# A change to a kernel

A Trainium2 kernel in Tile for eight cores. Each change is traced through the code before it is run; then its result is given, and at the end why.

## The inputs

From the reference program:

~~~python
kernel_name = 'mk_seq_preln_d1_jaxref_r8_c0f5d7'
_drawn_inputs = setup_float32
def setup_float32(seed: int=0):
    np.random.seed(seed)
    _w = jnp.asarray
    def _L0_attn_setup():
        import jax, jax.numpy as jnp
        import numpy as np
        EPS = 1e-08
        def log_g(x):
            return jnp.where(x >= 0, jnp.log(jax.nn.relu(x) + 0.5 + EPS), -jax.nn.softplus(-x) + EPS)
        key = jax.random.key(0)
        k_x, k_w = jax.random.split(key)
        B, S, D, H = (8, 512, 128, 128)
        x_t = jax.random.normal(k_x, (B, S, D), dtype=jnp.float32)
        std = np.sqrt(2.0 / (5.0 * (3 * H)))
        W = jax.random.normal(k_w, (3 * H, D), dtype=jnp.float32) * std
        return {'x_t': x_t, 'W': W}
    _L0_attn_in = _L0_attn_setup()
    def _L0_ffn_setup():
        import jax, jax.numpy as jnp
        import numpy as np
        B, S, D, E, F = (2, 256, 128, 8, 512)
        key = jax.random.key(0)
        k1, k2, k3, k4 = jax.random.split(key, 4)
        x = jax.random.normal(k1, (B, S, D), dtype=jnp.float32)
        gate_w = jax.random.normal(k2, (E, D), dtype=jnp.float32) * 0.02
        w1 = jax.random.normal(k3, (E, D, F), dtype=jnp.float32) * 0.02
        w2 = jax.random.normal(k4, (E, F, D), dtype=jnp.float32) * 0.02
        return {'x': x, 'gate_w': gate_w, 'w1': w1, 'w2': w2}
    _L0_ffn_in = _L0_ffn_setup()
    _d = {'L0_attn_x_t': _L0_attn_in['x_t'], 'L0_attn_W': _L0_attn_in['W'], 'L0_ffn_gate_w': _L0_ffn_in['gate_w'], 'L0_ffn_w1': _L0_ffn_in['w1'], 'L0_ffn_w2': _L0_ffn_in['w2']}
    _x0 = _d['L0_attn_x_t']
    _d['L0_attn_x_t'] = jax.random.normal(jax.random.fold_in(jax.random.key(0), 1), (16, 256, 128), dtype=_x0.dtype)
    del _x0
    return _d
def setup_float32(seed=0):
    import zlib
    import numpy as np
    out = dict(_drawn_inputs(seed))
    spreads = {}
    factors = {}
    for name, (base, spread) in spreads.items():
        noise = np.random.default_rng([zlib.crc32(name.encode()), seed]).standard_normal(out[name].shape)
        drawn = base * np.exp(spread * noise) if base else spread * noise
        out[name] = jnp.asarray(drawn.astype(out[name].dtype))
    for name, factor in factors.items():
        out[name] = (out[name] * factor).astype(out[name].dtype)
    return out
def setup_inputs():
    return {k: jnp.asarray(v).astype(jnp.bfloat16) for k, v in setup_float32(0).items()}
~~~

## The kernel

This version passes the check below.

~~~python
import concourse.bass as bass
from concourse import mybir
from concourse.libnrt import PhysicalAddress
from concourse.replica_groups import get_dma_mask_from_physical, logical_to_physical_core_id
AF = mybir.ActivationFunctionType
OP = mybir.AluOpType
AX = mybir.AxisListType
BF = mybir.dt.bfloat16
F16 = mybir.dt.float16
F32 = mybir.dt.float32
F32R = mybir.dt.float32r
U32 = mybir.dt.uint32
I32 = mybir.dt.int32
ET = mybir.EngineType
B, S, D, E, F = 16, 256, 128, 8, 512
T = 4
C = 64
NS = E * C
NX = D + E + 1
LN_EPS = 1e-05
EPS = 1e-08
def mask_to_root(arm, r):
    base = arm.logical - arm.logical % 8
    node = arm.node_id_4
    return get_dma_mask_from_physical(logical_to_physical_core_id(base + r, node), logical_to_physical_core_id(base, node))
def input_shard_spec():
    return {"L0_attn_x_t": (("core_a", "core_b", "hbm"), None, None)}
def kernel(tc, ins, outs):
    nc = tc.nc
    out = outs[0]
    x_in = ins["L0_attn_x_t"]
    w_in = ins["L0_attn_W"]
    gw_in = ins["L0_ffn_gate_w"]
    w1_in = ins["L0_ffn_w1"]
    w2_in = ins["L0_ffn_w2"]
    with (
        tc.sbuf_pool(name="const", bufs=1) as cp,
        tc.sbuf_pool(name="work", bufs=8) as wp,
        tc.tile_pool(name="psa", bufs=3, space=bass.MemoryType.PSUM) as psa,
        tc.tile_pool(name="psb", bufs=2, space=bass.MemoryType.PSUM) as psb,
        tc.tile_pool(name="psr", bufs=1, space=bass.MemoryType.PSUM) as psr,
        tc.tile_pool(name="psx", bufs=2, space=bass.MemoryType.PSUM) as psx,
    ):
        x = cp.tile([128, 2, 2, D], BF, name="x")
        gw = cp.tile([E, D], BF, name="gw")
        xv = x_in[:, :, :].rearrange("b (p j) d -> b p j d", j=2)
        nc.sync.dma_start(out=x[:, 0], in_=xv[0])
        nc.scalar.dma_start(out=x[:, 1], in_=xv[1])
        wT = cp.tile([128, 3, 128], BF, name="wT")
        nc.sync.dma_start_transpose(out=wT[:].rearrange("d c p -> d (c p)"), in_=w_in[:, :])
        nc.sync.dma_start(out=gw[:], in_=gw_in[:, :])
        w1 = cp.tile([128, E, F], BF, name="w1")
        w2 = cp.tile([128, E, 4, D], BF, name="w2")
        for e, n in ((0, 2), (2, 2), (4, 4)):
            nc.sync.dma_start(out=w1[:, e : e + n], in_=w1_in[e : e + n, :, :].rearrange("e d f -> d e f"))
            nc.sync.dma_start(out=w2[:, e : e + n], in_=w2_in[e : e + n, :, :].rearrange("e (p c) d -> p e c d", c=4))
        eps = cp.tile([128, 1], F32, name="eps")
        mhalf = cp.tile([128, 2], F32, name="mhalf")
        onesb = cp.tile([128, 128], BF, name="onesb")
        many = cp.tile([128, 128], BF, name="many")
        ident = cp.tile([128, 128], BF, name="ident")
        identr = cp.tile([128, 128], F32R, name="identr")
        cent = cp.tile([128, 128], BF, name="cent")
        aug = cp.tile([128, 2, NX], F32R, name="aug")
        tri = cp.tile([128, 128], BF, name="tri")
        iota8 = cp.tile([128, 2, E], F32, name="iota8")
        base = cp.tile([1, 2, E], BF, name="base")
        iotas = cp.tile([128, NS], F16, name="iotas")
        iotap = cp.tile([128, 4], F32, name="iotap")
        every = [cp.tile([128, 8, 2, D], BF, name=f"every{b}") for b in range(2)]
        st = cp.tile([128, 4, 6], F32, name="st")
        mv = cp.tile([128, 4, 2], F32, name="mv")
        sd = cp.tile([128, 4], F32, name="sd")
        rs = cp.tile([128, 4], F32R, name="rs")
        xcT = [cp.tile([128, 2, 128], F32, name=f"xcT{b}") for b in range(2)]
        xrb = cp.tile([128, 4, 128], BF, name="xrb")
        xnT = [cp.tile([128, S], BF, name=f"xnT{b}") for b in range(2)]
        sp = [cp.tile([128, 2, S], F32, name=f"sp{b}") for b in range(2)]
        dd = [cp.tile([128, S], F32, name=f"d{b}") for b in range(2)]
        gsum = cp.tile([E, 1], F32, name="gsum")
        gm = cp.tile([E, 1], F32, name="gm")
        gwc = cp.tile([E, D], F32R, name="gwc")
        xr = cp.tile([128, 4, 128], F32R, name="xr")
        fg = [cp.tile([128, S], F32, name=f"fg{b}") for b in range(2)]
        sh = [cp.tile([128, S], F32, name=f"sh{b}") for b in range(2)]
        gg = [cp.tile([128, S], F32, name=f"gg{b}") for b in range(2)]
        v = [cp.tile([128, S], F32, name=f"v{b}") for b in range(2)]
        hT = [cp.tile([128, S], F32R, name=f"hT{b}") for b in range(2)]
        res = [cp.tile([128, 2, D], BF, name=f"res{b}") for b in range(2)]
        m8 = [cp.tile([128, 2, 8], F32, name=f"m8{b}") for b in range(2)]
        i8 = [cp.tile([128, 2, 8], U32, name=f"i8{b}") for b in range(2)]
        mask = [cp.tile([128, 2, E], BF, name=f"mask{b}") for b in range(2)]
        tie = [cp.tile([128, 2], BF, name=f"tie{b}") for b in range(2)]
        prod = [cp.tile([128, 2, E], F32, name=f"prod{b}") for b in range(2)]
        slot = [cp.tile([128, 2], F32R, name=f"slot{b}") for b in range(2)]
        lg = [cp.tile([128, 2, E + 1], F32, name=f"lg{b}") for b in range(2)]
        sq = cp.tile([128, D], BF, name="sq")
        ss = [cp.tile([128, 2], F32, name=f"ss{b}") for b in range(2)]
        vs = [cp.tile([128, 2], F32, name=f"vs{b}") for b in range(2)]
        rs2 = [cp.tile([128, 2], F32, name=f"rs2{b}") for b in range(2)]
        xc = [cp.tile([128, 2, D], BF, name=f"xc{b}") for b in range(2)]
        P = [cp.tile([128, 2, NS], BF, name=f"P{b}") for b in range(2)]
        xs = [[cp.tile([128, NS // n], BF, name=f"xs{b}{i}") for i in range(n)] for b, n in ((0, 2), (1, 2))]
        srow = [cp.tile([128, S], F16, name=f"srow{b}") for b in range(2)]
        PT = [[cp.tile([128, S], BF, name=f"PT{b}{q}") for q in range(4)] for b in range(2)]
        most = cp.tile([1, 1], I32, name="most")
        warm = cp.tile([128, 1], F32, name="warm")
        def stats(b):
            for j in range(2):
                nc.vector.bn_stats(st[:, 2 * b + j], x[:, b, j])
        def spread(b):
            for j in range(2):
                nc.vector.bn_aggr(mv[:, 2 * b + j], st[:, 2 * b + j])
        def deviation(b):
            bs = slice(2 * b, 2 * b + 2)
            nc.scalar.activation(sd[:, bs], mv[:, bs, 1], AF.Sqrt, bias=eps[:])
        def inverse(b):
            bs = slice(2 * b, 2 * b + 2)
            with nc.allow_low_precision(reason="scale of a bf16 value"):
                nc.vector.reciprocal(rs[:, bs], sd[:, bs])
        def turned(b, px):
            for j in range(2):
                nc.tensor.transpose(px[:, j], x[:, b, j], ident[:])
            nc.scalar.copy(xrb[:, 2 * b : 2 * b + 2], px[:])
        def centred(b, pc):
            nc.tensor.matmul(pc[:], lhsT=cent[:], rhs=xrb[:, 2 * b : 2 * b + 2], start=True, stop=True)
        def spread_inverse(b, pn):
            for j in range(2):
                u = 2 * b + j
                nc.tensor.matmul(pn[:, j], lhsT=rs[:, u : u + 1].to_broadcast([128, 128]), rhs=identr[:], start=True, stop=True)
        def normed(b, pn):
            nc.vector.tensor_tensor(xnT[b][:].rearrange("d (p j) -> d j p", j=2), xcT[b][:], pn[:], op=OP.mult)
        def gates(b):
            g = psa.tile([128, 2, S], F32, tag="pa", name="gfi")
            for c in range(2):
                nc.tensor.matmul(g[:, c], lhsT=wT[:, c], rhs=xnT[b][:], start=True, stop=True)
            nc.scalar.activation(sp[b][:], g[:], AF.Softplus, scale=-1.0)
        def drive(b, gh):
            nc.vector.scalar_tensor_tensor(gg[b][:], gh[b][:], 0.5 + EPS, sh[b][:], op0=OP.add, op1=OP.max)
        def weigh(b, eng):
            eng.scalar_tensor_tensor(v[b][:], fg[b][:], 1.0, gg[b][:], op0=OP.subtract, op1=OP.mult)
        def scan(b):
            nc.vector.tensor_tensor_scan(hT[b][:], fg[b][:], v[b][:], 0.0, op0=OP.mult, op1=OP.add)
        def add_state(b):
            for j in range(2):
                hj = hT[b][:].rearrange("d (p j) -> d j p", j=2)[:, j]
                nc.tensor.matmul(x1[b][:, j], lhsT=hj, rhs=aug[:, 1], start=False, stop=j == 1)
        def logits(b, eng):
            if eng is nc.scalar:
                for j in range(2):
                    eng.copy(lg[b][:, j], x1[b][:, j, D:NX])
            else:
                eng.tensor_copy(lg[b][:], x1[b][:, :, D:NX])
        def peak(b):
            for j in range(2):
                nc.vector.max(m8[b][:, j], lg[b][:, j, 0:E])
        def squares(b, j):
            nc.scalar.activation(sq[:], x1[b][:, j, 0:D], AF.Square, bias=lg[b][:, j, E : E + 1], accum_out=ss[b][:, j : j + 1])
        def variance(b, js, eng):
            eng.tensor_scalar(vs[b][:, js], ss[b][:, js], 1.0 / D, LN_EPS, op0=OP.mult, op1=OP.add)
        def rstd(b, js):
            nc.gpsimd.tensor_tensor(rs2[b][:, js], vs[b][:, js], mhalf[:, js], op=OP.pow)
        def onehot(b):
            nc.vector.tensor_tensor(mask[b][:], lg[b][:, :, 0:E], m8[b][:, :, 0:1].to_broadcast([128, 2, E]), op=OP.is_equal)
        def ties(b):
            nc.vector.tensor_tensor(tie[b][:], m8[b][:, :, 0], m8[b][:, :, 1], op=OP.is_equal)
        t = {}
        def first(b):
            pool, tag = ((psr, "pr"), (psb, "pb"))[b]
            rk = t["rk", b] = pool.tile([128, 4, E], F32, tag=tag, name="rk")
            nc.tensor.matmul(rk[:, 0:2], lhsT=onesb[0:1, :], rhs=base[:], start=True, stop=False)
        def rank(b):
            rk = t["rk", b]
            nc.tensor.matmul(rk[:, 0:2], lhsT=tri[:], rhs=mask[b][:], start=False, stop=False)
            nc.tensor.matmul(rk[:, 1], lhsT=onesb[:], rhs=mask[b][:, 0], start=False, stop=True)
        def counts():
            rk = t["rk", 1]
            for i in range(2):
                for j in range(2):
                    nc.tensor.matmul(rk[:, 2 + i], lhsT=onesb[:], rhs=mask[i][:, j], start=False, stop=False, skip_group_check=True)
            for i in range(2):
                nc.tensor.matmul(rk[:, 2 + i, 0:2], lhsT=many[:], rhs=tie[i][:], start=False, stop=i == 1, skip_group_check=True)
        def centre(b):
            for j in range(2):
                nc.scalar.activation(xc[b][:, j], x1[b][:, j, 0:D], AF.Identity, bias=lg[b][:, j, E : E + 1])
        def pick(b, j):
            with nc.allow_low_precision(reason="the sums are whole numbers below 512"):
                nc.vector.scalar_tensor_tensor(prod[b][:, j], mask[b][:, j], 1.0, t["rk", b][:, j], op0=OP.mult, op1=OP.mult,
                                               accum_out=slot[b][:, j : j + 1])
        def spread_slots(b):
            psl = t["psl", b] = psr.tile([128, 2, 128], F32, tag="pr", name="psl")
            for j in range(2):
                nc.tensor.matmul(psl[:, j], lhsT=slot[b][:, j : j + 1].to_broadcast([128, 128]), rhs=identr[:], start=True, stop=True)
        def slotrow(b, eng):
            if eng is nc.scalar:
                eng.copy(srow[b][:], t["psl", b][:].rearrange("p t q -> p (t q)"))
            else:
                eng.tensor_copy(srow[b][:], t["psl", b][:].rearrange("p t q -> p (t q)"))
        def sortmat(b, j):
            nc.vector.tensor_scalar(P[b][:, j], iotas[:], slot[b][:, j : j + 1].bitcast(F32), rs2[b][:, j : j + 1], op0=OP.is_equal, op1=OP.mult)
        def gather(b, j):
            if j == 0:
                if b == 0:
                    t["xs", b] = [psa.tile([128, NS // 2], F32, tag="pa", name="pxs")[:] for _ in range(2)]
                else:
                    pxs = psb.tile([128, NS], F32, tag="pb", name="pxs")
                    t["xs", b] = [pxs[:, i * 256 : (i + 1) * 256] for i in range(2)]
                    t["xs", b, "all"] = pxs
            if b == 0:
                for i in range(2):
                    nc.tensor.matmul(t["xs", b][i], lhsT=xc[b][:, j], rhs=P[b][:, j, i * 256 : (i + 1) * 256], start=j == 0, stop=j == 1)
            else:
                nc.tensor.matmul(t["xs", b, "all"][:], lhsT=xc[b][:, j], rhs=P[b][:, j], start=j == 0, stop=j == 1)
        def sorted_rows(b, i, eng):
            if eng is nc.scalar:
                eng.copy(xs[b][i][:], t["xs", b][i])
            else:
                eng.tensor_copy(xs[b][i][:], t["xs", b][i])
        def unsortmat(b, q):
            nc.vector.tensor_scalar(PT[b][q][:], srow[b][:], iotap[:, q : q + 1], None, op0=OP.is_equal)
        def up(b, q):
            h = t["h", b, q] = psa.tile([128, 2, 4, C], F32, tag="pa", name="h")
            for k in range(2):
                e = 2 * q + k
                n = E // len(xs[b])
                for c in range(4):
                    nc.tensor.matmul(h[:, k, c], lhsT=w1[:, e, c::4], rhs=xs[b][e // n][:, (e % n) * C : (e % n + 1) * C],
                                     start=True, stop=True)
        def act(b, q):
            g = t["g", b, q] = wp.tile([128, 2, 4, C], BF, name="g")
            nc.scalar.activation(g[:], t["h", b, q][:], AF.Gelu)
        def down(b, q):
            pool, tag = ((psb, "pb"), (psb, "pb"), (psr, "pr"), (psb, "pb"))[q]
            o = t["o", b, q] = pool.tile([128, D], F32, tag=tag, name="o")
            for c in range(4):
                for k in range(2):
                    nc.tensor.matmul(o[k * C : (k + 1) * C], lhsT=t["g", b, q][:, k, c], rhs=w2[:, 2 * q + k, c], start=c == 0, stop=c == 3)
        def outb(b, q):
            ob = t["ob", b, q] = wp.tile([128, D], BF, name="ob")
            nc.vector.tensor_copy(ob[:], t["o", b, q][:])
        def back(b, q):
            for j in range(2):
                nc.tensor.matmul(x1[b][:, j, 0:D], lhsT=PT[b][q][:, j * 128 : (j + 1) * 128], rhs=t["ob", b, q][:],
                                 start=False, stop=q == 3 and j == 1, skip_group_check=True)
        def result(b, eng):
            if eng is nc.scalar:
                eng.copy(res[b][:], x1[b][:, :, 0:D])
            else:
                eng.tensor_copy(res[b][:], x1[b][:, :, 0:D])
        def largest():
            nc.vector.tensor_reduce(most[:], t["rk", 1][0:1, 2:4].rearrange("p b e -> p (b e)"), axis=AX.X, op=OP.max)
        def every_expert():
            xa = cp.tile([128, 4, D], BF, name="xa")
            xaT = cp.tile([128, 4, 128], BF, name="xaT")
            mf = cp.tile([128, 4, E], F32, name="mf")
            acc = cp.tile([128, 4, D], F32, name="acc")
            for b in range(2):
                for j in range(2):
                    u = 2 * b + j
                    nc.tensor.matmul(x1[b][:, j], lhsT=xr[:, u], rhs=aug[:, 0], start=j == 0, stop=False)
                add_state(b)
                nc.vector.tensor_copy(acc[:, 2 * b : 2 * b + 2], x1[b][:, :, 0:D])
                for j in range(2):
                    nc.vector.max_index(i8[b][:, j], m8[b][:, j], lg[b][:, j, 0:E])
                nc.vector.tensor_tensor(mf[:, 2 * b : 2 * b + 2], iota8[:], i8[b][:, :, 0:1].to_broadcast([128, 2, E]), op=OP.is_equal)
                for j in range(2):
                    u = 2 * b + j
                    nc.vector.tensor_scalar(xa[:, u], xc[b][:, j], rs2[b][:, j : j + 1], None, op0=OP.mult)
                    pa = psb.tile([128, 128], BF, tag="pb", name="pa")
                    nc.tensor.transpose(pa[:], xa[:, u], ident[:])
                    nc.vector.tensor_copy(xaT[:, u], pa[:])
            for e in range(E):
                ga = wp.tile([128, 4, 4, 128], BF, name="ga")
                for c in range(4):
                    ha = psa.tile([128, 4, 128], F32, tag="pa", name="ha")
                    nc.tensor.matmul(ha[:], lhsT=w1[:, e, c::4], rhs=xaT[:], start=True, stop=True)
                    nc.scalar.activation(ga[:, c], ha[:], AF.Gelu)
                for u in range(4):
                    oa = psb.tile([128, D], F32, tag="pb", name="oa")
                    for c in range(4):
                        nc.tensor.matmul(oa[:], lhsT=ga[:, c, u], rhs=w2[:, e, c], start=c == 0, stop=c == 3)
                    nc.vector.scalar_tensor_tensor(acc[:, u], oa[:], mf[:, u, e : e + 1], acc[:, u], op0=OP.mult, op1=OP.add)
            for b in range(2):
                nc.gpsimd.tensor_copy(res[b][:], acc[:, 2 * b : 2 * b + 2])
        def warmup(n):
            pw = psr.tile([128, 128], F32, tag="pr", name="pw")
            for _ in range(n):
                nc.tensor.matmul(pw[:], lhsT=cent[:], rhs=cent[:], start=True, stop=True)
        def linger(n):
            pb = psa.tile([128, 256], F32, tag="pa", name="linger")
            for _ in range(n):
                nc.tensor.matmul(pb[:], lhsT=identr[:], rhs=fg[0][:].bitcast(F32R), start=True, stop=True)
        def busy(n, pool=psa, tag="pa"):
            pb = pool.tile([128, 512], F32, tag=tag, name="busy")
            for _ in range(n):
                nc.tensor.matmul(pb[:], lhsT=ident[:], rhs=x[:].rearrange("p b j d -> p (b j d)"), start=True, stop=True)
        with tc.manual_schedule(engines={ET.PE, ET.Activation, ET.DVE, ET.Pool}):
            nc.vector.memset(onesb[:], 1.0)
            nc.vector.memset(eps[:], LN_EPS)
            nc.vector.memset(many[:], 128.0)
            nc.vector.memset(mhalf[:], -0.5)
            for i in range(2):
                nc.vector.memset(aug[:, i, D + E : NX].bitcast(F32), (-1.0 if i == 0 else 1.0) / D)
            nc.gpsimd.affine_select(out=ident[:], in_=onesb[:], compare_op=OP.is_equal, fill=0.0, base=0,
                                    pattern=[[-1, 128]], channel_multiplier=1)
            nc.gpsimd.tensor_scalar(cent[:], ident[:], 1.0 / D, None, op0=OP.subtract)
            nc.gpsimd.tensor_copy(identr[:], ident[:])
            nc.gpsimd.tensor_copy(aug[:, 0, 0:D], ident[:])
            nc.gpsimd.iota(iotas[:], pattern=[[1, NS]], base=0, channel_multiplier=0, allow_small_or_imprecise_dtypes=True)
            nc.gpsimd.iota(iotap[:], pattern=[[2 * C, 4]], base=0, channel_multiplier=1, allow_small_or_imprecise_dtypes=True)
            nc.scalar.activation(warm[:], eps[:], AF.Sqrt)
            px = [psx.tile([128, 2, 128], BF, tag="px", name="pxr") for b in range(2)]
            pc = [psa.tile([128, 2, 128], F32, tag="pa", name="pc") for b in range(2)]
            pn = [psb.tile([128, 2, 128], F32, tag="pb", name="pn") for b in range(2)]
            warmup(8)
            stats(0)
            turned(0, px[0])
            spread(0)
            deviation(0)
            stats(1)
            warmup(2)
            turned(1, px[1])
            spread(1)
            warmup(1)
            centred(0, pc[0])
            warmup(2)
            nc.scalar.copy(xcT[0][:], pc[0][:])
            inverse(0)
            deviation(1)
            centred(1, pc[1])
            spread_inverse(0, pn[0])
            warmup(2)
            inverse(1)
            nc.vector.tensor_copy(xcT[1][:], pc[1][:])
            normed(0, pn[0])
            spread_inverse(1, pn[1])
            normed(1, pn[1])
            gates(0)
            gates(1)
            nc.gpsimd.tensor_copy(xr[:], xrb[:])
            nc.gpsimd.affine_select(out=tri[:], in_=onesb[:], compare_op=OP.is_gt, fill=0.0, base=0,
                                    pattern=[[1, 128]], channel_multiplier=-1)
            nc.gpsimd.iota(base[:], pattern=[[0, 2], [C, E]], base=0, channel_multiplier=0, allow_small_or_imprecise_dtypes=True)
            nc.gpsimd.iota(iota8[:], pattern=[[0, 2], [1, E]], base=0, channel_multiplier=0, allow_small_or_imprecise_dtypes=True)
            for b in range(2):
                nc.gpsimd.memset(every[b][:].bitcast(F32), 0.0)
            nc.vector.tensor_reduce(gsum[:], gw[:], axis=AX.X, op=OP.add)
            nc.vector.tensor_scalar(gm[:], gsum[:], 1.0 / D, None, op0=OP.mult)
            nc.vector.tensor_scalar(gwc[:], gw[:], gm[:], None, op0=OP.subtract)
            gh = [psb.tile([128, S], F32, tag="pb", name="gh") for b in range(2)]
            for b in range(2):
                nc.tensor.matmul(gh[b][:], lhsT=wT[:, 2], rhs=xnT[b][:], start=True, stop=True)
            pg = psr.tile([128, E], F32R, tag="pr", name="pg")
            nc.tensor.transpose(pg[:], gwc[:], identr[0:E, 0:E])
            busy(2)
            nc.vector.tensor_copy(aug[:, 0, D : D + E], pg[:])
            nc.vector.tensor_scalar(aug[:, 1, 0 : D + E], aug[:, 0, 0 : D + E], -1.0, None, op0=OP.mult)
            for b in range(2):
                nc.vector.tensor_tensor(dd[b][:], sp[b][:, 0], sp[b][:, 1], op=OP.subtract)
            x1 = []
            for b in range(2):
                xl = psx.tile([128, 2, NX], F32, tag="px", name="x1")
                for j in range(2):
                    nc.tensor.matmul(xl[:, j], lhsT=xr[:, 2 * b + j], rhs=aug[:, 0], start=j == 0, stop=False)
                x1.append(xl)
            for b in range(2):
                nc.scalar.activation(sh[b][:], gh[b][:], AF.Sigmoid)
            for b in range(2):
                nc.scalar.activation(fg[b][:], dd[b][:], AF.Sigmoid, scale=-1.0)
            nc.scalar.activation(warm[:], mhalf[:, 0:1], AF.Gelu)
            drive(0, gh)
            drive(1, gh)
            weigh(0, nc.vector)
            weigh(1, nc.vector)
            scan(0)
            scan(1)
            linger(10)
            add_state(0)
            add_state(1)
            plan = [
                (19.64, peak, 0), (19.92, onehot, 0), (20.00, variance, 0, slice(0, 1), nc.vector), (20.01, logits, 1, nc.vector),
                (20.23, peak, 1), (20.38, variance, 0, slice(1, 2), nc.vector), (20.40, pick, 0, 0), (20.47, pick, 0, 1),
                (20.55, onehot, 1), (20.70, sortmat, 0, 0), (21.04, pick, 1, 0), (21.05, pick, 1, 1),
                (21.20, sortmat, 0, 1), (21.45, variance, 1, slice(0, 2), nc.vector), (21.50, ties, 0), (21.51, ties, 1),
                (21.80, sortmat, 1, 0), (21.93, sortmat, 1, 1), (23.80, largest),
                (24.30, sorted_rows, 1, 0, nc.vector), (24.31, sorted_rows, 1, 1, nc.vector), (24.45, slotrow, 1, nc.vector),
                (24.50, unsortmat, 0, 0), (24.60, unsortmat, 0, 1), (24.70, unsortmat, 0, 2), (24.80, unsortmat, 0, 3),
                (25.40, outb, 0, 0), (25.50, outb, 0, 1), (25.60, outb, 0, 2), (25.65, outb, 0, 3),
                (25.70, unsortmat, 1, 0), (25.71, unsortmat, 1, 1), (25.72, unsortmat, 1, 2), (25.73, unsortmat, 1, 3),
                (27.40, result, 0, nc.vector), (27.80, outb, 1, 0), (28.00, outb, 1, 1), (28.20, outb, 1, 2), (28.40, outb, 1, 3),
                (19.42, logits, 0, nc.scalar), (19.51, squares, 0, 0), (19.86, squares, 0, 1), (20.28, squares, 1, 0), (20.97, squares, 1, 1),
                (20.62, centre, 0), (21.47, centre, 1),
                (20.20, rstd, 0, slice(0, 1)), (20.70, rstd, 0, slice(1, 2)), (21.50, rstd, 1, slice(0, 2)),
                (22.70, sorted_rows, 0, 0, nc.scalar), (22.71, sorted_rows, 0, 1, nc.scalar), (23.20, slotrow, 0, nc.scalar),
                (23.35, act, 0, 0), (23.60, act, 0, 1), (24.10, act, 0, 2), (24.95, act, 0, 3), (25.10, act, 1, 0),
                (25.20, act, 1, 1), (26.35, act, 1, 2), (26.50, act, 1, 3), (29.50, result, 1, nc.scalar),
                (20.02, first, 0), (20.03, first, 1), (20.15, rank, 0), (20.20, busy, 1), (20.80, rank, 1), (20.90, busy, 1), (20.95, busy, 1), (23.50, counts),
                (21.10, gather, 0, 0), (21.65, gather, 0, 1), (22.05, spread_slots, 0),
                (23.10, up, 0, 0), (23.40, up, 0, 1), (23.60, gather, 1, 0), (23.65, gather, 1, 1), (23.90, up, 0, 2), (24.35, spread_slots, 1),
                (24.40, up, 0, 3), (24.70, up, 1, 0), (24.90, up, 1, 1), (26.30, up, 1, 2),
                (25.30, down, 0, 0), (25.31, down, 0, 1), (25.55, down, 0, 2), (25.62, down, 0, 3), (26.40, up, 1, 3),
                (26.80, back, 0, 0), (26.90, back, 0, 1), (27.00, back, 0, 2), (27.10, back, 0, 3),
                (27.50, down, 1, 0), (27.60, down, 1, 1), (27.90, down, 1, 2), (28.10, down, 1, 3),
                (28.70, back, 1, 0), (28.80, back, 1, 1), (28.90, back, 1, 2), (29.00, back, 1, 3),
            ]
            for _, stage, *args in sorted(plan, key=lambda p: p[0]):
                stage(*args)
            n = nc.values_load(most[0:1, 0:1], engines=[ET.PE, ET.Activation, ET.DVE, ET.Pool], min_val=0, max_val=S + S * 128)
        with tc.If(n > C, preferred_fallthrough_block=False):
            every_expert()
        with tc.collective(replica_groups=[list(range(8))], shared_outs=[every[0][:], every[1][:]], sems=2) as cc:
            sems = cc.sems
            for arm in tc.SwitchCoreId([ET.Pool], n=256):
                me = arm.logical % 8
                if me == 0:
                    total = 0
                    for r in range(1, 8):
                        total += bin(mask_to_root(arm, r)).count("1")
                    cc.wait_entry_barrier(synchronizes=[every[0][:], every[1][:]])
                    for b in range(2):
                        cc.wait_inc(sems[b], total, acquire=[every[b][:]])
                else:
                    root = PhysicalAddress.from_phys(logical_to_physical_core_id(arm.logical - me, arm.node_id_4), node_id=arm.node_id_4)
                    for b in range(2):
                        cc.remote_dma(every[b][:, me], res[b][:], remote_sem=sems[b], pid=root.pnc, routing_id=root.rid,
                                      dma_engine_mask=mask_to_root(arm, me))
        ov = out[:, :, :].rearrange("(r b) (p j) d -> b p r j d", r=8, j=2)
        nc.sync.dma_start(out=ov[0][:, 0], in_=res[0][:])
        nc.scalar.dma_start(out=ov[0][:, 1:4], in_=every[0][:, 1:4])
        nc.scalar.dma_start(out=ov[0][:, 4:8], in_=every[0][:, 4:8])
        nc.scalar.dma_start(out=ov[1][:, 0], in_=res[1][:])
        nc.sync.dma_start(out=ov[1][:, 1:4], in_=every[1][:, 1:4])
        nc.sync.dma_start(out=ov[1][:, 4:8], in_=every[1][:, 4:8])
~~~

## The check

Each version is built for the chip and then run in the instruction-level simulator with its race detector on. The run must end, and the outputs must be finite and agree with the reference within bounds. A version can fail by a data race, a semaphore race, a deadlock, NaN or inf, wrong values, a read of memory that it has not written, or a refusal by the build. The simulator fills memory that was never written with NaN and refuses most reads of bytes that still belong to an earlier tile. Tile gives a tile its slot at its first write; tiles of one tag take their slots in the order in which the code first writes them, while other ready work may be reordered; a deadlock over slots is found when the kernel is built.

## Change 1, to the kernel above

~~~diff
--- before.py
+++ after.py
@@ -36,9 +36,8 @@
     with (
         tc.sbuf_pool(name="const", bufs=1) as cp,
         tc.sbuf_pool(name="work", bufs=8) as wp,
-        tc.tile_pool(name="psa", bufs=3, space=bass.MemoryType.PSUM) as psa,
+        tc.tile_pool(name="psa", bufs=4, space=bass.MemoryType.PSUM) as psa,
         tc.tile_pool(name="psb", bufs=2, space=bass.MemoryType.PSUM) as psb,
-        tc.tile_pool(name="psr", bufs=1, space=bass.MemoryType.PSUM) as psr,
         tc.tile_pool(name="psx", bufs=2, space=bass.MemoryType.PSUM) as psx,
     ):
         x = cp.tile([128, 2, 2, D], BF, name="x")
@@ -57,7 +56,6 @@
         eps = cp.tile([128, 1], F32, name="eps")
         mhalf = cp.tile([128, 2], F32, name="mhalf")
         onesb = cp.tile([128, 128], BF, name="onesb")
-        many = cp.tile([128, 128], BF, name="many")
         ident = cp.tile([128, 128], BF, name="ident")
         identr = cp.tile([128, 128], F32R, name="identr")
         cent = cp.tile([128, 128], BF, name="cent")
@@ -90,7 +88,8 @@
         m8 = [cp.tile([128, 2, 8], F32, name=f"m8{b}") for b in range(2)]
         i8 = [cp.tile([128, 2, 8], U32, name=f"i8{b}") for b in range(2)]
         mask = [cp.tile([128, 2, E], BF, name=f"mask{b}") for b in range(2)]
-        tie = [cp.tile([128, 2], BF, name=f"tie{b}") for b in range(2)]
+        cnt = cp.tile([1, 2, E + 1], F32, name="cnt")
+        total = cp.tile([1, 2], F32, name="total")
         prod = [cp.tile([128, 2, E], F32, name=f"prod{b}") for b in range(2)]
         slot = [cp.tile([128, 2], F32R, name=f"slot{b}") for b in range(2)]
         lg = [cp.tile([128, 2, E + 1], F32, name=f"lg{b}") for b in range(2)]
@@ -162,12 +161,9 @@
             nc.gpsimd.tensor_tensor(rs2[b][:, js], vs[b][:, js], mhalf[:, js], op=OP.pow)
         def onehot(b):
             nc.vector.tensor_tensor(mask[b][:], lg[b][:, :, 0:E], m8[b][:, :, 0:1].to_broadcast([128, 2, E]), op=OP.is_equal)
-        def ties(b):
-            nc.vector.tensor_tensor(tie[b][:], m8[b][:, :, 0], m8[b][:, :, 1], op=OP.is_equal)
         t = {}
         def first(b):
-            pool, tag = ((psr, "pr"), (psb, "pb"))[b]
-            rk = t["rk", b] = pool.tile([128, 4, E], F32, tag=tag, name="rk")
+            rk = t["rk", b] = psb.tile([128, 4, E], F32, tag="pb", name="rk")
             nc.tensor.matmul(rk[:, 0:2], lhsT=onesb[0:1, :], rhs=base[:], start=True, stop=False)
         def rank(b):
             rk = t["rk", b]
@@ -177,9 +173,7 @@
             rk = t["rk", 1]
             for i in range(2):
                 for j in range(2):
-                    nc.tensor.matmul(rk[:, 2 + i], lhsT=onesb[:], rhs=mask[i][:, j], start=False, stop=False, skip_group_check=True)
-            for i in range(2):
-                nc.tensor.matmul(rk[:, 2 + i, 0:2], lhsT=many[:], rhs=tie[i][:], start=False, stop=i == 1, skip_group_check=True)
+                    nc.tensor.matmul(rk[:, 2 + i], lhsT=onesb[:], rhs=mask[i][:, j], start=False, stop=j == 1, skip_group_check=True)
         def centre(b):
             for j in range(2):
                 nc.scalar.activation(xc[b][:, j], x1[b][:, j, 0:D], AF.Identity, bias=lg[b][:, j, E : E + 1])
@@ -188,7 +182,7 @@
                 nc.vector.scalar_tensor_tensor(prod[b][:, j], mask[b][:, j], 1.0, t["rk", b][:, j], op0=OP.mult, op1=OP.mult,
                                                accum_out=slot[b][:, j : j + 1])
         def spread_slots(b):
-            psl = t["psl", b] = psr.tile([128, 2, 128], F32, tag="pr", name="psl")
+            psl = t["psl", b] = psa.tile([128, 2, 128], F32, tag="pa", name="psl")
             for j in range(2):
                 nc.tensor.matmul(psl[:, j], lhsT=slot[b][:, j : j + 1].to_broadcast([128, 128]), rhs=identr[:], start=True, stop=True)
         def slotrow(b, eng):
@@ -230,11 +224,11 @@
             g = t["g", b, q] = wp.tile([128, 2, 4, C], BF, name="g")
             nc.scalar.activation(g[:], t["h", b, q][:], AF.Gelu)
         def down(b, q):
-            pool, tag = ((psb, "pb"), (psb, "pb"), (psr, "pr"), (psb, "pb"))[q]
+            pool, tag = ((psb, "pb"), (psa, "pa"))[(b, q) in ((0, 2), (1, 0), (1, 2))]
             o = t["o", b, q] = pool.tile([128, D], F32, tag=tag, name="o")
             for c in range(4):
                 for k in range(2):
-                    nc.tensor.matmul(o[k * C : (k + 1) * C], lhsT=t["g", b, q][:, k, c], rhs=w2[:, 2 * q + k, c], start=c == 0, stop=c == 3)
+                    nc.tensor.matmul(o[k * C : (k + 1) * C, :], lhsT=t["g", b, q][:, k, c], rhs=w2[:, 2 * q + k, c], start=c == 0, stop=c == 3)
         def outb(b, q):
             ob = t["ob", b, q] = wp.tile([128, D], BF, name="ob")
             nc.vector.tensor_copy(ob[:], t["o", b, q][:])
@@ -247,8 +241,12 @@
                 eng.copy(res[b][:], x1[b][:, :, 0:D])
             else:
                 eng.tensor_copy(res[b][:], x1[b][:, :, 0:D])
+        def counted():
+            for i in range(2):
+                nc.vector.tensor_scalar(cnt[:, i, 0:E], t["rk", 1][0:1, 2 + i], 1.0, None, op0=OP.mult, op1=OP.add, accum_out=total[:, i : i + 1])
         def largest():
-            nc.vector.tensor_reduce(most[:], t["rk", 1][0:1, 2:4].rearrange("p b e -> p (b e)"), axis=AX.X, op=OP.max)
+            nc.vector.tensor_scalar(cnt[:, :, E], total[:], float(C - S), None, op0=OP.add)
+            nc.vector.tensor_reduce(most[:], cnt[:].rearrange("p b e -> p (b e)"), axis=AX.X, op=OP.max)
         def every_expert():
             xa = cp.tile([128, 4, D], BF, name="xa")
             xaT = cp.tile([128, 4, 128], BF, name="xaT")
@@ -283,7 +281,7 @@
             for b in range(2):
                 nc.gpsimd.tensor_copy(res[b][:], acc[:, 2 * b : 2 * b + 2])
         def warmup(n):
-            pw = psr.tile([128, 128], F32, tag="pr", name="pw")
+            pw = psa.tile([128, 128], F32, tag="pa", name="pw")
             for _ in range(n):
                 nc.tensor.matmul(pw[:], lhsT=cent[:], rhs=cent[:], start=True, stop=True)
         def linger(n):
@@ -297,7 +295,6 @@
         with tc.manual_schedule(engines={ET.PE, ET.Activation, ET.DVE, ET.Pool}):
             nc.vector.memset(onesb[:], 1.0)
             nc.vector.memset(eps[:], LN_EPS)
-            nc.vector.memset(many[:], 128.0)
             nc.vector.memset(mhalf[:], -0.5)
             for i in range(2):
                 nc.vector.memset(aug[:, i, D + E : NX].bitcast(F32), (-1.0 if i == 0 else 1.0) / D)
@@ -350,7 +347,7 @@
             gh = [psb.tile([128, S], F32, tag="pb", name="gh") for b in range(2)]
             for b in range(2):
                 nc.tensor.matmul(gh[b][:], lhsT=wT[:, 2], rhs=xnT[b][:], start=True, stop=True)
-            pg = psr.tile([128, E], F32R, tag="pr", name="pg")
+            pg = psa.tile([128, E], F32R, tag="pa", name="pg")
             nc.tensor.transpose(pg[:], gwc[:], identr[0:E, 0:E])
             busy(2)
             nc.vector.tensor_copy(aug[:, 0, D : D + E], pg[:])
@@ -381,31 +378,31 @@
                 (19.64, peak, 0), (19.92, onehot, 0), (20.00, variance, 0, slice(0, 1), nc.vector), (20.01, logits, 1, nc.vector),
                 (20.23, peak, 1), (20.38, variance, 0, slice(1, 2), nc.vector), (20.40, pick, 0, 0), (20.47, pick, 0, 1),
                 (20.55, onehot, 1), (20.70, sortmat, 0, 0), (21.04, pick, 1, 0), (21.05, pick, 1, 1),
-                (21.20, sortmat, 0, 1), (21.45, variance, 1, slice(0, 2), nc.vector), (21.50, ties, 0), (21.51, ties, 1),
-                (21.80, sortmat, 1, 0), (21.93, sortmat, 1, 1), (23.80, largest),
-                (24.30, sorted_rows, 1, 0, nc.vector), (24.31, sorted_rows, 1, 1, nc.vector), (24.45, slotrow, 1, nc.vector),
+                (21.20, sortmat, 0, 1), (21.45, variance, 1, slice(1, 2), nc.vector),
+                (22.05, sortmat, 1, 0), (22.50, sortmat, 1, 1), (23.30, counted), (24.44, largest),
+                (24.30, sorted_rows, 1, 0, nc.vector), (24.31, sorted_rows, 1, 1, nc.vector), (23.20, slotrow, 1, nc.vector),
                 (24.50, unsortmat, 0, 0), (24.60, unsortmat, 0, 1), (24.70, unsortmat, 0, 2), (24.80, unsortmat, 0, 3),
                 (25.40, outb, 0, 0), (25.50, outb, 0, 1), (25.60, outb, 0, 2), (25.65, outb, 0, 3),
                 (25.70, unsortmat, 1, 0), (25.71, unsortmat, 1, 1), (25.72, unsortmat, 1, 2), (25.73, unsortmat, 1, 3),
                 (27.40, result, 0, nc.vector), (27.80, outb, 1, 0), (28.00, outb, 1, 1), (28.20, outb, 1, 2), (28.40, outb, 1, 3),
                 (19.42, logits, 0, nc.scalar), (19.51, squares, 0, 0), (19.86, squares, 0, 1), (20.28, squares, 1, 0), (20.97, squares, 1, 1),
                 (20.62, centre, 0), (21.47, centre, 1),
-                (20.20, rstd, 0, slice(0, 1)), (20.70, rstd, 0, slice(1, 2)), (21.50, rstd, 1, slice(0, 2)),
+                (20.20, rstd, 0, slice(0, 1)), (20.70, rstd, 0, slice(1, 2)), (21.25, variance, 1, slice(0, 1), nc.gpsimd), (21.40, rstd, 1, slice(0, 1)), (22.00, rstd, 1, slice(1, 2)),
                 (22.70, sorted_rows, 0, 0, nc.scalar), (22.71, sorted_rows, 0, 1, nc.scalar), (23.20, slotrow, 0, nc.scalar),
                 (23.35, act, 0, 0), (23.60, act, 0, 1), (24.10, act, 0, 2), (24.95, act, 0, 3), (25.10, act, 1, 0),
-                (25.20, act, 1, 1), (26.35, act, 1, 2), (26.50, act, 1, 3), (29.50, result, 1, nc.scalar),
-                (20.02, first, 0), (20.03, first, 1), (20.15, rank, 0), (20.20, busy, 1), (20.80, rank, 1), (20.90, busy, 1), (20.95, busy, 1), (23.50, counts),
-                (21.10, gather, 0, 0), (21.65, gather, 0, 1), (22.05, spread_slots, 0),
-                (23.10, up, 0, 0), (23.40, up, 0, 1), (23.60, gather, 1, 0), (23.65, gather, 1, 1), (23.90, up, 0, 2), (24.35, spread_slots, 1),
-                (24.40, up, 0, 3), (24.70, up, 1, 0), (24.90, up, 1, 1), (26.30, up, 1, 2),
-                (25.30, down, 0, 0), (25.31, down, 0, 1), (25.55, down, 0, 2), (25.62, down, 0, 3), (26.40, up, 1, 3),
+                (25.20, act, 1, 1), (25.25, act, 1, 2), (25.27, act, 1, 3), (29.50, result, 1, nc.scalar),
+                (20.02, first, 0), (20.03, first, 1), (20.15, rank, 0), (20.20, busy, 1), (20.80, rank, 1), (20.90, busy, 1), (20.95, busy, 1),  (22.055, counts),
+                (21.10, gather, 0, 0), (21.65, gather, 0, 1), (22.05, spread_slots, 0), (22.06, spread_slots, 1),
+                (23.10, up, 0, 0), (23.40, up, 0, 1), (23.60, gather, 1, 0), (23.65, gather, 1, 1), (23.90, up, 0, 2),
+                (24.40, up, 0, 3), (24.70, up, 1, 0), (24.90, up, 1, 1), (25.20, up, 1, 2),
+                (25.30, down, 0, 0), (25.31, down, 0, 1), (25.55, down, 0, 2), (25.62, down, 0, 3), (25.22, up, 1, 3),
                 (26.80, back, 0, 0), (26.90, back, 0, 1), (27.00, back, 0, 2), (27.10, back, 0, 3),
                 (27.50, down, 1, 0), (27.60, down, 1, 1), (27.90, down, 1, 2), (28.10, down, 1, 3),
                 (28.70, back, 1, 0), (28.80, back, 1, 1), (28.90, back, 1, 2), (29.00, back, 1, 3),
             ]
             for _, stage, *args in sorted(plan, key=lambda p: p[0]):
                 stage(*args)
-            n = nc.values_load(most[0:1, 0:1], engines=[ET.PE, ET.Activation, ET.DVE, ET.Pool], min_val=0, max_val=S + S * 128)
+            n = nc.values_load(most[0:1, 0:1], engines=[ET.PE, ET.Activation, ET.DVE, ET.Pool], min_val=0, max_val=S * E)
         with tc.If(n > C, preferred_fallthrough_block=False):
             every_expert()
         with tc.collective(replica_groups=[list(range(8))], shared_outs=[every[0][:], every[1][:]], sems=2) as cc:
~~~

### Trace

1. Hunks in order.
 - Pools: `psa` goes from 3 to 4 bufs and `psr` is removed.
 - `many` and `tie` are removed. `cnt` [1,2,9] F32 and `total` [1,2] F32 are added.
 - `ties` is removed and `first` takes both `rk` tiles from tag "pb".
 - `counts` loses its tie matmuls; its stop flag is now `j == 1`.
 - `spread_slots`, `warmup` and `pg` move to tag "pa".
 - `down` uses "pa" for (0,2), (1,0), (1,2), else "pb", and its output slice gains `, :`.
 - `counted` is new, and `largest` now reads `cnt` and `total`.
 - Plan: `variance`/`rstd` of b=1 are split per j, one `variance` on gpsimd; `sortmat 1`, `largest`, `counts`, `spread_slots 1`, `slotrow 1`, `up 1 2/3` and `act 1 2/3` move.
 - `max_val` becomes `S * E`.

2. PSUM space. Banks: psa 4 + psb 2 + psx 2 = 8; before, 3+2+1+2 = 8. The largest "pa" tile, `h` [2,4,64] F32, is 2048 bytes, and `g` [2,256] F32 is 2048: one bank each. The Trainium skill's PSUM page gives 8 banks of 2 KiB per partition, so the pools fit exactly.

3. Leftover names. Does any line still use `psr`, `many`, `tie` or `ties`? Users of psr were `first`, `spread_slots`, `down`, `warmup` and `pg`, all edited. `many` had its memset and `counts`; `tie` had `ties` and `counts`. The new plan has no `ties` entry. Closed.

4. "pa" before the plan. First writes: pw(8), pw(2), pw(1), pc0, pw(2), pc1, pw(2), g0, g1, pg, busy, linger. Tile 5 needs pw(8)'s slot, which only PE touches. pc0 is read by `nc.scalar.copy(xcT[0][:], pc[0][:])`, written before `centred(1...)`. g0 and g1 are read by Softplus inside `gates`. In a four-slot turn pg reuses pc1's slot or an idle one; pc1's copy precedes it in code. busy takes a pw slot, and linger can take g0's after Softplus, which depends on nothing later on PE. No cycle.

5. "pa" in the plan, sorted. The three busy tiles at 20.20, 20.90 and 20.95 have no readers. `gather 0 0` (21.10) writes xs0a and xs0b; `spread_slots 0` (22.05) psl0; `spread_slots 1` (22.06) psl1. Four are live, exactly the four slots. Next is `up 0 0` at 23.10: it can take xs0a's slot, read for the last time by `sorted_rows 0 0` at 22.70. `up 0 1` (23.40) can take xs0b's, released at 22.71. `up 0 2` (23.90) and `up 0 3` (24.40) come after both slotrows at 23.20. Could `slotrow 0` on ACT wait behind something needing `up 0 0`? At 23.20 it precedes `act 0 0` at 23.35. No cycle there.

6. Later "pa". h03 (24.40), h10 (24.70) and h11 (24.90) are live when act 0 3 (24.95), 1 0 (25.10) and 1 1 (25.20) release them. At time 25.20 the list puts `act 1 1` before `up 1 2`; `up 1 3` is 25.22, and acts 1 2 and 1 3 follow at 25.25 and 25.27. Live count never passes 3. `down 0 2` (25.55), `down 1 0` (27.50) and `down 1 2` (27.90) find released slots. Eight `g` tiles have eight work slots: bufs=8. Closed.

7. "pb". rk0 and rk1 are written at 20.02/20.03 after `drive` has read both gh. rk0 ends at `pick 0 1` (20.47). rk1's last reader is now `counted` at 23.30, as `largest` reads SBUF. pxs is first written at 23.60, with both earlier tiles finished. `sorted_rows 1` (24.30, 24.31) ends pxs. `down 0 0` and `0 1` take two slots; `down 0 3` (25.62) follows outb 0 0 and 0 1 at 25.40 and 25.50. `down 1 1` (27.60) and `1 3` (28.10) find slots. No allocation needs a release placed after it.

8. Written bits in rk1. `first(1)` starts over rk[:,0:2] and, by the skill's PSUM page, clears the bits of the whole bank in all four quadrants. `rank` starts nothing. In `counts` j=0 finds rk[:,2+i] clear and overwrites; j=1 adds. For i=0 and i=1 the columns are disjoint. Counts follow `onehot 1` (20.55) and write all 32 columns' upper half before `counted`. psl's second start clears bits only and its first half is already complete.

9. Values of the guard. `counted` copies rk row 0 times 1.0 into cnt[:, i, 0:8] and accumulates by `op1=OP.add` into total[:, i]. Operands are [1,8] PSUM and [1,8] SBUF, one PSUM input, all fp32. Is `None` with op1 and accum_out a legal form? The skill's Vector page names `tensor_scalar` with an accumulator output as an existing form; how the builder takes op1 is not printed. If op1 is the reduction, no ties give 256, and column 8 is 256 + (64-256) = 64. Then `n > C` depends on the counts alone. One tie gives 65, which takes the exact branch as before. The maximum, 2048-192 = 1856, is within 2048.

10. Is all of `cnt` written before the reduce? Columns 0..7 by `counted` at 23.30, column 8 in `largest`, before its reduce at 24.44. `most` is then loaded after the plan. Yes.

11. Does `total = 0` in the core switch rebind the tile's name that the closures use? It is the same function scope, but `counted` and `largest` run in the plan loop earlier, and `every_expert` does not touch `total`. The rebind is harmless.

12. b=1 scale. squares 1 0 (20.28) feeds Pool's `variance 1` j=0 (21.25), then rstd j=0 (21.40). squares 1 1 (20.97) feeds DVE variance j=1 (21.45), then rstd j=1 (22.00). `sortmat 1 0` at 22.05 reads rs2 j=0; `sortmat 1 1` at 22.50 reads j=1; both are written. Pool operands are SBUF only. The two engines write different 4-byte columns of vs[1], so nothing conflicts. `gather 1` at 23.60 follows both sortmats.

13. Bank conflicts. counts on PE against pick 1 and `counted` on DVE touch one tile, so the tracked dependencies order them. `slotrow 1` on DVE and `slotrow 0` on ACT read separate tiles, separate banks. `srow[1]` is ready before 25.70.

14. Weighing. No tag runs out, no operand is unwritten, and the tie guard keeps its meaning. The riskiest access is `counted`'s accumulator form; its add over eight fp32 counts is closed by `op1=OP.add, accum_out=total[:, i : i + 1]`, short of the builder's unprinted handling. psl1 filling the fourth slot is closed by sorted_rows 0 at 22.70 before `up 0 0`. The forecast is a pass.

Verdict before the run: it passes the check (chance of passing: 83 in 100).

### Result

The version passed the check.

## Why change 1 passed

A near version read memory that it had not written, or went out of bounds:

~~~text
concourse.bass_interp.WorkerFailure: Worker process crashed during simulation: 1 (exit code 1), 2 (exit code 1), 3 (exit code 1), 4 (exit code 1), 5 (exit code 1), 6 (exit code 1), 7 (exit code 1), 8 (exit code 1)
Worker 1 raised RuntimeError: Attempt to read data for sbuf tensor rs21_191 (id: 75) accessed memory that's uninitialized
(The other workers' errors are in this exception's `raised`, and on stderr.)
~~~

From that version to this one (the hunks that bear on the fault; 13 others are left out):

~~~diff
--- before.py
+++ after.py
@@ -383,6 +379,6 @@
                 (20.23, peak, 1), (20.38, variance, 0, slice(1, 2), nc.vector), (20.40, pick, 0, 0), (20.47, pick, 0, 1),
                 (20.55, onehot, 1), (20.70, sortmat, 0, 0), (21.04, pick, 1, 0), (21.05, pick, 1, 1),
-                (21.20, sortmat, 0, 1), (21.45, variance, 1, slice(1, 2), nc.vector), (21.50, ties, 0), (21.51, ties, 1),
-                (21.80, sortmat, 1, 0), (21.93, sortmat, 1, 1), (24.44, largest),
+                (21.20, sortmat, 0, 1), (21.45, variance, 1, slice(1, 2), nc.vector),
+                (22.05, sortmat, 1, 0), (22.50, sortmat, 1, 1), (23.30, counted), (24.44, largest),
                 (24.30, sorted_rows, 1, 0, nc.vector), (24.31, sorted_rows, 1, 1, nc.vector), (23.20, slotrow, 1, nc.vector),
                 (24.50, unsortmat, 0, 0), (24.60, unsortmat, 0, 1), (24.70, unsortmat, 0, 2), (24.80, unsortmat, 0, 3),
~~~

The plan was easiest to break at the second column of `rs2[1]`. `sortmat` takes `rs2[b][:, j : j + 1]` as its second scalar, and only `rstd` writes that tile. Stages are called in the order of their plan numbers, so a read placed before its write is traced first and nothing makes it wait.

This version has `(21.40, rstd, 1, slice(0, 1))` and `(22.00, rstd, 1, slice(1, 2))`. Their readers follow: `(22.05, sortmat, 1, 0)` and `(22.50, sortmat, 1, 1)`.

The near version shows what this placement prevents. Its `rstd` entries are not printed; the hunks left out are given as not bearing on the fault, so these entries are taken to be the same. It had `(21.80, sortmat, 1, 0), (21.93, sortmat, 1, 1)`. Column 0 was written at 21.40, before 21.80. Column 1 was read at 21.93, before its write at 22.00. The message names `rs21_191`, the tile `f"rs2{b}"` for b=1, as uninitialized. It does not name the instruction, but `sortmat(1, 1)` is the only read placed before its write.

In the kernel before the change, `(21.50, rstd, 1, slice(0, 2))` wrote both columns before 21.80. The rule, that a read of a scalar's column must not precede the first write of that same column, comes from the code's order and the message.

On a chip. No chip run of this version is shown, and a pass in the simulator leaves that open.

The trace in hindsight. The forecast was right. Step 12 decided it: "`sortmat 1 0` at 22.05 reads rs2 j=0; `sortmat 1 1` at 22.50 reads j=1; both are written." The writes stand at 21.40 and 22.00, so this is the order the near version lacked for column 1.

One citation in step 9 is false: the Vector page speaks only of an op that also writes out its accumulator, and it is the PSUM and SBUF pages that name `tensor_scalar` in that form. The form itself exists, so the forecast does not change. Recounts agree: 4 + 2 + 2 = 8 banks, four live "pa" tiles at 22.06, 256 + 64 - 256 = 64, and 2048 - 192 = 1856.

Step 9 left open whether the builder accepts `None` with `op1=OP.add` and `accum_out`, and step 14 ranked that riskiest. The pass settles that it builds and runs in the simulator. The If branch with ties is not known to have run.

To carry over. When a hand-ordered plan splits a producer into column slices or moves its consumer, compare each slice's write position with the read of that same slice. Here one column was 0.07 on the wrong side in the near version.
